# A change to a kernel

A Trainium2 kernel in Tile for eight cores. Each change is traced through the code before it is run; then its result is given, and at the end why.

## The inputs

From the reference program:

~~~python
kernel_name = 'mk_audio_tower_d2_tok_audfeat512_r4_5506f5'
~~~

The reference program's inputs, by name, type and shape, before any split over the cores:

~~~text
x: bfloat16 [64, 375, 128]
L0_tok_g1: bfloat16 [128]
L0_tok_b1: bfloat16 [128]
L0_tok_Wq: bfloat16 [4, 128, 128]
L0_tok_bq: bfloat16 [4, 128]
L0_tok_Wk: bfloat16 [4, 128, 128]
L0_tok_bk: bfloat16 [4, 128]
L0_tok_Wv: bfloat16 [4, 128, 128]
L0_tok_bv: bfloat16 [4, 128]
L0_tok_Wo: bfloat16 [512, 128]
L0_tok_bo: bfloat16 [128]
L0_tok_g2: bfloat16 [128]
L0_tok_b2: bfloat16 [128]
L0_tok_Wf: bfloat16 [128, 128]
L0_tok_bf: bfloat16 [128]
L0_attn_W: bfloat16 [128, 128]
L0_attn_b: bfloat16 [128]
L0_ffn_Ins_tk: bfloat16 [1, 16, 128]
L0_ffn_gate_w: bfloat16 [128, 8]
L0_ffn_expert_w: bfloat16 [8, 128, 128]
L0_ffn_expert_b: bfloat16 [8, 128]
L0_ffn_gamma_w: bfloat16 [8, 128]
L0_ffn_beta_w: bfloat16 [8, 128, 128]
L0_ffn_rmod_w: bfloat16 [128, 8]
L1_ffn_Wg: bfloat16 [128, 8]
L1_ffn_W1: bfloat16 [8, 128, 256]
L1_ffn_b1: bfloat16 [8, 256]
L1_ffn_W2: bfloat16 [8, 256, 128]
L1_ffn_b2: bfloat16 [8, 128]
~~~

## The kernel

This version passes the check below. Parts that the changes do not touch are left out, as marked.

~~~python
import numpy as np
from concourse import mybir
import concourse.bass as bass
A = mybir.ActivationFunctionType
O = mybir.AluOpType
X = mybir.AxisListType.X
f32 = mybir.dt.float32
f16 = mybir.dt.float16
bf16 = mybir.dt.bfloat16
NB = 8
T = 247
P = 124
NF = 124
EPS = 1e-5
def input_shard_spec():
    return {"x": (("core_a", "core_b", "hbm"), None, None)}
def _tables():
    p = np.arange(P)
    f = np.arange(NF)
    dft = np.zeros((P, 2, 2, NF))
    icos = np.zeros((NF, 2, P))
    isin = np.zeros((NF, 2, P))
# ... lines 23 to 36 left out
    t32 = np.concatenate([dft.reshape(P, -1), corr, ctab, oneh], 1).astype(np.float32)
    t16 = np.concatenate([icos.reshape(NF, -1), isin.reshape(NF, -1)], 1).astype(np.float16)
    iota = np.broadcast_to((np.arange(64) + 1.0)[None, :, None], (P, 64, 8))
    iota = np.where(iota > 61, -5.0, iota).reshape(P, 512).astype(np.float16)
    eye = np.eye(128, dtype=np.float32)
    return t32, t16, iota, eye
def kernel(tc, ins, outs):
    nc = tc.nc
    out = outs[0]
    V, S, G, TE = nc.vector, nc.scalar, nc.gpsimd, nc.tensor
    t32, t16, iota_np, eye = _tables()
# ... lines 48 to 50 left out
    d_eye = nc.inline_tensor(eye, name="tabeye")
    with (
        tc.tile_pool(name="const", bufs=1) as cp,
        tc.tile_pool(name="work", bufs=2) as wp,
        tc.psum_pool(name="ps", bufs=8) as pp,
    ):
        zcm = tc.tile_pool(name="prep", bufs=1)
        zp = zcm.__enter__()
        def psum(shape, dt=f32, name="ps"):
            return pp.tile(shape, dt, name=name, tag="ps")
        xk = cp.tile([128, NB, 128], bf16, name="xk")
        xq = cp.tile([P, NB, 2, 128], bf16, name="xq")
        xin = ins["x"]
        for h in range(2):
# ... lines 65 to 70 left out
            for i in range(2):
                nc.sync.dma_start(out=xq[123:124, bs, i, :], in_=xin[bs, 374:375, :].rearrange("b t d -> t b d"))
        ident32 = cp.tile([128, 128], f32, name="ident32")
        nc.scalar.dma_start(out=ident32[:], in_=d_eye[:])
        ident16 = cp.tile([128, 128], f16, name="ident16")
        identb = cp.tile([128, 128], bf16, name="identb")
        V.tensor_copy(ident16[:], ident32[:])
        V.tensor_copy(identb[:], ident32[:])
        def load(name, shape, ap, dt=bf16, eng=None):
            t = zp.tile(shape, dt, name="w_" + name)
            (eng or nc.scalar).dma_start(out=t[:], in_=ap)
            return t
        I = {k[3:] if k.startswith("L0_") else k: ins[k][tuple(slice(None) for _ in ins[k].shape)] for k in ins}
# ... lines 84 to 88 left out
        vecs = zp.tile([128, 16], bf16, name="vecs")
# ... lines 90 to 93 left out
        rows = cp.tile([1, 512], bf16, name="rows")
# ... lines 95 to 98 left out
        tab32 = cp.tile([P, 2 * 2 * NF + 3 * NF], f32, name="tab32")
        nc.sync.dma_start(out=tab32[:], in_=d_t32[:])
        tab16 = cp.tile([P, 2, 2, P], f16, name="tab16")
        nc.sync.dma_start(out=tab16[:].rearrange("p a b c -> p (a b c)"), in_=d_t16[:])
        iota16 = cp.tile([P, 64, 8], f16, name="iota16")
# ... lines 104 to 125 left out
        ones16 = cp.tile([128, 1], f16, name="ones16")
        V.memset(ones16[:], 1.0)
        epsc = cp.tile([128, 1], f32, name="epsc")
        V.memset(epsc[:], EPS)
        v32 = cp.tile([128, 16], f32, name="v32")
        V.tensor_copy(v32[:, 0:12], vecs[:, 0:12])
        g1c, b1c, g2c, b2c = (v32[:, j : j + 1] for j in range(4))
        r32 = cp.tile([1, 512], f32, name="r32")
        V.tensor_copy(r32[:, 0:384], rows[:, 0:384])
        gb32 = cp.tile([128, 128], f32, name="gb32")
        V.tensor_copy(gb32[:], gb[:])
        def trans4(src, name):
            ps = psum([128, 4, 128], bf16)
            for h in range(4):
                TE.transpose(ps[:, h, :], src[:, h, :], identb[:])
            t = zp.tile([128, 4, 128], bf16, name=name)
            S.copy(t[:], ps[:])
            return t
# ... lines 144 to 146 left out
        def sub_row0(dst_hi, dst_lo, full, n, name, row0=None):
            bc = psum([128, n])
            TE.matmul(bc[:], ones1[:, :], full[0:1, :], start=True, stop=True)
            d = (zp if row0 is None or dst_hi is not None else cp).tile([128, n], f32, name=name)
            V.tensor_tensor(out=d[:], in0=full, in1=bc[:], op=O.subtract)
            if row0 is not None:
                V.tensor_copy(d[0:1, :], row0)
            if dst_hi is not None:
                V.tensor_copy(dst_hi, d[:])
                V.tensor_tensor(out=dst_lo, in0=d[:], in1=dst_hi, op=O.subtract)
            return d
        ones1 = cp.tile([1, 128], f32, name="ones1")
        V.memset(ones1[:], 1.0)
        at_hi = cp.tile([128, 4, 128], f16, name="at_hi")
        at_lo = cp.tile([128, 4, 128], f16, name="at_lo")
# ... lines 162 to 164 left out
        at = zp.tile([128, 4, 128], f32, name="at")
        V.tensor_scalar(out=at[:], in0=ps_a[:], scalar1=g1c, scalar2=float(128 ** -0.5), op0=O.mult, op1=O.mult)
        V.tensor_tensor(out=at[:], in0=at[:], in1=gb32[:].unsqueeze(1).broadcast_to([128, 4, 128]), op=O.mult)
        b1b = zp.tile([128, 1], bf16, name="b1b")
        V.tensor_copy(b1b[:], vecs[:, 1:2])
# ... lines 170 to 174 left out
        bqv = zp.tile([128, 8], f32, name="bqv")
        V.tensor_tensor(out=bqv[:], in0=ps_u[:, 0:8], in1=v32[:, 4:12], op=O.add)
        wkT32 = zp.tile([128, 4, 128], f32, name="wkT32")
        S.copy(wkT32[:], wkT[:])
        wo32 = zp.tile([128, 4, 128], f32, name="wo32")
# ... lines 180 to 183 left out
        u = zp.tile([128, 4], f32, name="u")
        V.tensor_scalar(out=u[:], in0=ps_u2[:, 0:4], scalar1=g1c, scalar2=float(128 ** -0.5), op0=O.mult, op1=O.mult)
        at2 = zp.tile([128, 4, 128], f32, name="at2")
# ... lines 187 to 189 left out
        zrow = zp.tile([1, 512], f32, name="zrow")
# ... lines 191 to 193 left out
        vo_hi = cp.tile([128, 4, 128], f16, name="vo_hi")
        vo_lo = cp.tile([128, 4, 128], f16, name="vo_lo")
# ... lines 196 to 198 left out
        vo = zp.tile([128, 4, 128], f32, name="vo")
        V.tensor_scalar(out=vo[:], in0=ps_v[:], scalar1=g1c, scalar2=None, op0=O.mult)
        b1row = zp.tile([1, 128], bf16, name="b1row")
        nc.scalar.dma_start(out=b1row[:], in_=I["tok_b1"].rearrange("(o d) -> o d", o=1))
# ... lines 203 to 205 left out
        crow = zp.tile([1, 128], f32, name="crow")
        V.tensor_tensor(out=crow[:], in0=ps_c[:], in1=r32[:, 0:128], op=O.add)
        V.tensor_tensor(out=crow[:], in0=crow[:], in1=b1row[:], op=O.add)
        crow4 = zp.tile([1, 4, 128], f32, name="crow4")
        V.tensor_scalar(out=crow4[:], in0=crow[:].unsqueeze(1).broadcast_to([1, 4, 128]), scalar1=0.25, scalar2=None, op0=O.mult)
        sub_row0(fl(vo_hi), fl(vo_lo), fl(vo), 512, "vo_d", row0=fl(crow4))
        wf32 = zp.tile([128, 128], f32, name="wf32")
        V.tensor_scalar(out=wf32[:], in0=wf[:], scalar1=g2c, scalar2=None, op0=O.mult)
        wff = zp.tile([128, 128], f32, name="wff")
# ... lines 215 to 217 left out
        frow = zp.tile([1, 128], f32, name="frow")
        V.tensor_tensor(out=frow[:], in0=ps_f[:], in1=r32[:, 128:256], op=O.add)
        wft = sub_row0(None, None, wf32[:], 128, "wft", row0=frow[:])
        aw32 = cp.tile([128, 128], f32, name="aw32")
        S.copy(aw32[:], aw[:])
        abrow = r32[:, 256:384]
        o16 = zp.tile([16, 1], bf16, name="o16")
# ... lines 225 to 227 left out
        imean = zp.tile([128, 1], f32, name="imean")
        V.tensor_copy(imean[:], ps_i[:])
        gmw32 = zp.tile([128, 16], f32, name="gmw32")
        V.tensor_copy(gmw32[:, 0:8], gmw[:])
        V.tensor_copy(gmw32[:, 8:16], rmw[:])
        btw32 = zp.tile([128, 8, 128], f32, name="btw32")
        S.copy(btw32[:], btw[:])
        ps_g = psum([128, 16])
        TE.matmul(ps_g[:], imean[:].broadcast_to([128, 128]), gmw32[:], start=True, stop=True)
        gam = cp.tile([128, 16], f32, name="gam")
        V.tensor_copy(gam[:], ps_g[:])
        we = cp.tile([128, 8, 128], f16, name="we")
        wtmp = zp.tile([128, 8, 128], f32, name="wtmp")
        V.tensor_tensor(out=wtmp[:], in0=ew[:], in1=ew0[:], op=O.subtract)
        V.tensor_tensor(out=we[:], in0=wtmp[:], in1=gam[:, 0:8].unsqueeze(2).broadcast_to([128, 8, 128]), op=O.mult)
        ebt = zp.tile([1, 8, 128], f32, name="ebt")
        V.tensor_tensor(out=ebt[:], in0=ebr[:], in1=gam[0:1, 0:8].unsqueeze(2).broadcast_to([1, 8, 128]), op=O.mult)
# ... lines 245 to 248 left out
        gwt = cp.tile([128, 8], f16, name="gwt")
        V.tensor_tensor(out=gwt[:], in0=gw[:], in1=gw0[:], op=O.subtract)
        V.tensor_copy(gwt[0:1, :], gam[0:1, 8:16])
        wgt = cp.tile([128, 8], f16, name="wgt")
        V.tensor_tensor(out=wgt[:], in0=wg2[:], in1=wg20[:], op=O.subtract)
        w1t = cp.tile([128, 8, 256], f16, name="w1t")
        G.tensor_tensor(out=w1t[:], in0=w1[:], in1=w10[:], op=O.subtract)
        G.tensor_copy(w1t[0:1, :, :], b1r[:])
        w2t = cp.tile([128, 8, 2, 128], f16, name="w2t")
        G.tensor_copy(w2t[:], w2[:])
        b2blk = cp.tile([32, 4, 128], f16, name="b2blk")
        V.memset(b2blk[:], 0.0)
        b2h = zp.tile([8, 128], f16, name="b2h")
        V.tensor_copy(b2h[:], b2t[:])
        for b in range(4):
            nc.sync.dma_start(out=b2blk[8 * b : 8 * b + 8, b, :], in_=b2h[:])
        osb = cp.tile([128, NB, 2, 128], bf16, name="osb")
        V.memset(osb[:], 0.0)
        zcm.__exit__(None, None, None)
        lcm = tc.tile_pool(name="late", bufs=1, reuse_waits="tile")
        lp = lcm.__enter__()
        def ln_stats(srcs, n, parts, name):
            st = wp.tile([128, n, 6], f32, name="st_" + name)
            mv = wp.tile([128, n, 2], f32, name="mv_" + name)
            for j, s in enumerate(srcs):
                V.bn_stats(out=st[:parts[j], j, :], in_=s)
            for j, s in enumerate(srcs):
                V.bn_aggr(out=mv[:parts[j], j, :], in_=st[:parts[j], j, :])
            rs = wp.tile([128, n], f32, name="rs_" + name)
            pm = min(parts)
            lv = wp.tile([128, n], f32, name="lv_" + name)
            if pm == max(parts):
                grp = [(slice(0, n), pm)]
            else:
                k = parts.index(pm)
                grp = [(slice(0, k), parts[0]), (slice(k, n), pm)]
            for sl, p_ in grp:
                S.activation(lv[:p_, sl], mv[:p_, sl, 1], A.Ln, bias=epsc[:p_, :])
                S.activation(rs[:p_, sl], lv[:p_, sl], A.Exp, scale=-0.5)
            return mv, rs
        def apply(eng, o, i, mv, rs, j, p_):
            eng.tensor_scalar(out=o, in0=i, scalar1=mv[:p_, j, 0:1], scalar2=rs[:p_, j : j + 1], op0=O.subtract, op1=O.mult)
        NP = NB // 2
        h4s, x5s, pgs = {}, {}, {}
        def front(u):
# ... lines 294 to 296 left out
            xkh = wp.tile([128, 2, 128], f16, name="xkh")
            xqh = wp.tile([P, 4, 128], f16, name="xqh")
            xg = wp.tile([P, 4, 128], f32, name="xg", tag="fA")
            for j in range(2):
                apply(V, xkh[:, j, :], xk[:, bs[j], :], mv, rs, j, 128)
            for j, (b, i) in enumerate(tiles):
                apply(G, xg[:, j, :], xq[:, bs[b], i, :], mv, rs, 2 + j, P)
            G.tensor_copy(xqh[:], xg[:])
            G.tensor_tensor(out=xg[:], in0=xg[:], in1=gb32[:P, :].unsqueeze(1).broadcast_to([P, 4, 128]), op=O.mult)
            V.memset(xkh[:, :, 0:1], 1.0)
            V.memset(xqh[:, :, 0:1], 1.0)
            pT = psum([128, 2 * 128 + 4 * P], f16)
            for j in range(2):
                TE.transpose(pT[:, j * 128 : j * 128 + 128], xkh[:, j, :], ident16[:])
            for j in range(4):
                TE.transpose(pT[:, 256 + j * P : 256 + (j + 1) * P], xqh[:, j, :], ident16[:P, :P])
            xT = wp.tile([128, 2 * 128 + 4 * P], f16, name="xT")
            V.tensor_copy(xT[:], pT[:])
            xkT = xT[:, 0:256]
            xqT = xT[:, 256:].rearrange("p (b t) -> p b t", b=2)
            KT = wp.tile([128, 4, 2, 128], f16, name="KT")
            for hp in range(2):
# ... lines 319 to 324 left out
            Vs = wp.tile([128, 2, 512], f16, name="Vs")
# ... lines 326 to 330 left out
            nm = wp.tile([P, 4, 4], bf16, name="nm")
# ... lines 332 to 335 left out
            E = wp.tile([128, 2, 4, 2 * P], f16, name="E")
            for b in range(2):
                for hp in range(2):
                    ps = psum([128, 2, 2 * P])
                    for h2 in range(2):
                        h = 2 * hp + h2
                        TE.matmul(ps[:, h2, :], KT[:, h, b, :], xqT[:, b, :], start=True, stop=False, skip_group_check=True)
                        for i in range(2):
                            TE.matmul(
                                ps[:, h2, i * P : i * P + P],
                                nm[:, 2 * b + i, h : h + 1].broadcast_to([P, 128]),
                                identb[:P, :P], start=False, stop=(i == 1), skip_group_check=True,
                            )
                    S.activation(E[:, b, 2 * hp : 2 * hp + 2, :], ps[:], A.Exp)
            psz = psum([P, 4, 128])
            pss = psum([P, 4, 4])
            zs = wp.tile([P, 4, 4, 128], f16, name="zs")
            rz = wp.tile([P, 4, 4], f32, name="rz")
            pso = []
            for j, (b, i) in enumerate(tiles):
                ps = psum([P, 4, 128])
                for h in range(4):
                    e = E[:, b, h, i * P : i * P + P]
                    TE.matmul(ps[:, h, :], e, Vs[:, b, h * 128 : h * 128 + 128], start=True, stop=True)
                    TE.matmul(pss[:, j, h : h + 1], e, ones16[:], start=True, stop=True)
                V.reciprocal(rz[:, j, :], pss[:, j, :])
                V.tensor_tensor(out=zs[:, j, :, :], in0=ps[:], in1=rz[:, j, :].unsqueeze(2).broadcast_to([P, 4, 128]), op=O.mult)
            for j in range(4):
                TE.matmul(psz[:, j, :], ident32[:P, :P], xg[:, j, :], start=True, stop=False)
                for h in range(4):
                    TE.matmul(psz[:, j, :], ident16[:P, :P], zs[:, j, h, :], start=False, stop=(h == 3))
            mv, rs = ln_stats([psz[:, j, :] for j in range(4)], 4, [P] * 4, "z")
            z = wp.tile([P, 4, 128], f32, name="z", tag="fB")
            for j in range(4):
                apply(V, z[:, j, :], psz[:, j, :], mv, rs, j, P)
            V.memset(z[:, :, 0:1], 1.0)
            pT = psum([128, 4 * P])
            for j in range(4):
                TE.transpose(pT[:, j * P : j * P + P], z[:, j, :], ident32[:P, :P])
            zT = wp.tile([128, 4, P], f32, name="zT")
# ... lines 376 to 379 left out
            h = wp.tile([P, 4, 128], f32, name="h")
            S.copy(h[:], psh[:])
            mv, rs = ln_stats([h[:, j, :] for j in range(4)], 4, [P] * 4, "a")
            x2 = wp.tile([P, 4, 128], f32, name="x2", tag="fA")
            for j in range(4):
                apply(V, x2[:, j, :], h[:, j, :], mv, rs, j, P)
            hx = wp.tile([P, 4, 128], f32, name="hx", tag="fB")
            G.tensor_tensor(out=hx[:], in0=h[:], in1=x2[:], op=O.add)
            psf = psum([128, 2, 2 * NF])
            for b in range(2):
                for i in range(2):
                    TE.matmul(psf[:, b, :], x2[:, 2 * b + i, :], dft[:, i, :], start=(i == 0), stop=(i == 1))
            xf = wp.tile([128, 2, 2, NF], f32, name="xf")
# ... lines 393 to 399 left out
            pw = wp.tile([NF, 2], f32, name="pw")
            mm = wp.tile([NF, 2], f32, name="mm")
            psc = psum([NF, 2, NF])
            for b in range(2):
                junk = wp.tile([NF, 256], f16, name="junk")
                S.activation(junk[:], psq[:, b, :, :], A.Square, accum_out=pw[:, b : b + 1])
                TE.matmul(psc[:, b, :], pw[:, b : b + 1].broadcast_to([NF, NF]), corrt, start=True, stop=True)
            sq = wp.tile([NF, 2, 2, 128], f16, name="sq")
            for b in range(2):
                t8 = wp.tile([NF, 8], f32, name="t8")
                V.max(out=t8[:], in_=psc[:, b, :])
                junk2 = wp.tile([NF, NF], f32, name="junk2")
                V.scalar_tensor_tensor(out=junk2[:], in0=psc[:, b, :], scalar=t8[:, 3:4], in1=ctab, op0=O.is_ge, op1=O.mult, accum_out=mm[:, b : b + 1])
                V.tensor_scalar(out=sq[:, b, :, :], in0=psq[:, b, :, :], scalar1=mm[:, b : b + 1], scalar2=None, op0=O.mult)
            pc = psum([P, 4, 128])
# ... lines 415 to 417 left out
            h2 = wp.tile([P, 4, 128], f32, name="h2")
            V.tensor_tensor(out=h2[:], in0=pc[:], in1=hx[:], op=O.add)
            mv, rs = ln_stats([h2[:, j, :] for j in range(4)], 4, [P] * 4, "b")
            x3 = wp.tile([P, 4, 128], f16, name="x3")
            for j in range(4):
                apply(G, x3[:, j, :], h2[:, j, :], mv, rs, j, P)
            V.memset(x3[:, :, 0:1], 1.0)
            pT = psum([128, 4, P], f16)
            for j in range(4):
                TE.transpose(pT[:, j, :], x3[:, j, :], ident16[:P, :P])
            x3T = wp.tile([128, 4, P], f16, name="x3T")
# ... lines 429 to 432 left out
            t84 = wp.tile([P, 4, 8], f32, name="t84")
            for j in range(4):
                V.max(out=t84[:, j, :], in_=psl[:, j, :])
            lg = wp.tile([P, 4, 8], f32, name="lg")
            V.tensor_tensor(out=lg[:], in0=psl[:], in1=t84[:, :, 0:1].broadcast_to([P, 4, 8]), op=O.subtract)
            mk = wp.tile([P, 4, 8], f32, name="mk")
            V.tensor_tensor(out=mk[:], in0=psl[:], in1=t84[:, :, 1:2].broadcast_to([P, 4, 8]), op=O.is_ge)
            ex = wp.tile([P, 4, 8], f32, name="ex")
            S.activation(ex[:], lg[:], A.Exp)
            sm = wp.tile([P, 4], f32, name="sm")
            V.tensor_reduce(out=sm[:], in_=ex[:], op=O.add, axis=X)
            V.reciprocal(sm[:], sm[:])
            V.tensor_tensor(out=ex[:], in0=ex[:], in1=mk[:], op=O.mult)
            cb = wp.tile([P, 4, 8], f32, name="cb")
            V.tensor_tensor(out=cb[:], in0=ex[:], in1=sm[:].unsqueeze(2).broadcast_to([P, 4, 8]), op=O.mult)
            pse = psum([P, 4, 128])
            for j in range(4):
                eo = wp.tile([P, 8, 128], f16, name="eo")
                for q in range(2):
                    ps = psum([P, 4, 128])
                    TE.matmul(ps[:], x3T[:, j, :], we[:, 4 * q : 4 * q + 4, :], start=True, stop=True)
                    if q == 0 or j % 2 == 0:
                        V.tensor_tensor(out=eo[:, 4 * q : 4 * q + 4, :], in0=ps[:], in1=cb[:, j, 4 * q : 4 * q + 4].unsqueeze(2).broadcast_to([P, 4, 128]), op=O.mult)
                    else:
                        for k in range(4):
                            S.activation(eo[:, 4 * q + k, :], ps[:, k, :], A.Copy, scale=cb[:, j, 4 * q + k : 4 * q + k + 1])
                for e in range(8):
                    TE.matmul(pse[:, j, :], ident16[:P, :P], eo[:, e, :], start=(e == 0), stop=(e == 7))
            h3 = wp.tile([P, 4, 128], f32, name="h3")
            V.tensor_tensor(out=h3[:], in0=pse[:], in1=h2[:], op=O.add)
            mv, rs = ln_stats([h3[:, j, :] for j in range(4)], 4, [P] * 4, "c")
            x4 = wp.tile([P, 4, 128], f16, name="x4")
# ... lines 465 to 469 left out
            x4T = wp.tile([128, 2, 2 * P], f16, name="x4T")
            S.copy(x4T[:].rearrange("p a b -> p (a b)"), pT[:].rearrange("p a b -> p (a b)"))
            E4 = wp.tile([P, 2, 2, 2 * P], f16, name="E4")
            nm4 = wp.tile([P, 4], bf16, name="nm4")
# ... lines 474 to 498 left out
            r4 = wp.tile([P, 4], f32, name="r4")
            V.reciprocal(r4[:], psm[:])
            h4 = wp.tile([P, 4, 128], f32, name="h4", bufs=4)
# ... lines 502 to 504 left out
            x5 = wp.tile([P, 4, 128], f16, name="x5", bufs=4)
            for j in range(4):
                apply(G, x5[:, j, :], h4[:, j, :], mv, rs, j, P)
            V.memset(x5[:, :, 0:1], 1.0)
            pT = psum([128, 4, P], f16)
            for j in range(4):
                TE.transpose(pT[:, j, :], x5[:, j, :], ident16[:P, :P])
            x5T = wp.tile([128, 4, P], f16, name="x5T")
# ... lines 513 to 516 left out
            mx = wp.tile([P, 4], f32, name="mx")
            V.tensor_reduce(out=mx[:], in_=psl[:], op=O.max, axis=X)
            lg = wp.tile([P, 4, 8], f32, name="lg5")
            V.tensor_tensor(out=lg[:], in0=psl[:], in1=mx[:].unsqueeze(2).broadcast_to([P, 4, 8]), op=O.subtract)
            S.activation(lg[:], lg[:], A.Exp)
            sm = wp.tile([P, 4], f32, name="sm5")
            V.tensor_reduce(out=sm[:], in_=lg[:], op=O.add, axis=X)
            V.reciprocal(sm[:], sm[:])
            g = u // 2
            if g not in pgs:
                pgs[g] = wp.tile([P, 2, 4, 8], f32, name="pg")
            pg = pgs[g]
            b0 = 2 * (u % 2)
            V.tensor_tensor(
                out=pg[:, :, b0 : b0 + 2, :].rearrange("p i b e -> p b i e"),
                in0=lg[:].rearrange("p (b i) e -> p b i e", b=2),
                in1=sm[:].rearrange("p (b i) -> p b i", b=2).unsqueeze(3).broadcast_to([P, 2, 2, 8]), op=O.mult)
            h4s[u], x5s[u] = h4, x5
        def select(g):
            pg = pgs[g]
            ps = psum([32, 2 * P])
            for i in range(2):
                TE.transpose(ps[:, i * P : i * P + P], pg[:, i, :, :].rearrange("p b e -> p (b e)"), ident32[:P, :P])
            pT = lp.tile([32, 2 * P], f32, name="pTs", bufs=2)
            S.copy(pT[:], ps[:])
            wk_ = lp.tile([32, T], f32, name="wksel", bufs=2)
            t8 = lp.tile([32, 8], f32, name="t8sel", bufs=2)
            cur = pT[:, 0:T]
            for r in range(8):
                V.max(out=t8[:], in_=cur)
                if r < 7:
                    V.match_replace(out=wk_[:], in_to_replace=t8[:], in_values=cur, imm_value=-1.0)
                    cur = wk_[:]
            mk = lp.tile([32, T], f32, name="mksel", bufs=2)
            V.tensor_scalar(out=mk[:], in0=pT[:, 0:T], scalar1=t8[:, 4:5], scalar2=None, op0=O.is_ge)
            gm = lp.tile([32, 2 * P], f16, name="gmsel", bufs=2)
            V.memset(gm[:], 0.0)
            V.tensor_tensor(out=gm[:, 0:T], in0=mk[:], in1=pT[:, 0:T], op=O.mult)
            cs = lp.tile([32, T], f32, name="cssel", bufs=2)
            V.tensor_tensor_scan(out=cs[:], data0=mk[:], data1=mk[:], initial=0.0, op0=O.add, op1=O.bypass)
            pos = lp.tile([32, 2 * P], f32, name="possel", bufs=2)
            V.memset(pos[:], 0.0)
            V.tensor_tensor(out=pos[:, 0:T], in0=cs[:], in1=mk[:], op=O.mult)
            ps = psum([P, 2, 32])
            for i in range(2):
                TE.transpose(ps[:, i, :], pos[:, i * P : i * P + P], ident32[:32, :32])
            posT = lp.tile([P, 2, 4, 8], f16, name="posT", bufs=2)
            V.tensor_copy(posT[:].rearrange("p a b c -> p a (b c)"), ps[:])
            p16 = lp.tile([P, 2, 4, 8], f16, name="p16", bufs=2)
            V.tensor_copy(p16[:], pg[:])
            return posT, p16, gm
        def back(u, posT, p16, gm):
            x5, h4 = x5s[u], h4s[u]
            sel = lp.tile([P, 2, 2, 64, 8], f16, name="sel", bufs=2)
            selT = lp.tile([128, 2, 2, 4, P], f16, name="selT", bufs=2)
            exT = lp.tile([128, 2, 8, 64], f16, name="exT", bufs=2)
            gcol = lp.tile([128, 2, 4], f32, name="gcol", bufs=2)
            for b in range(2):
                lb = 2 * (u % 2) + b
                for i in range(2):
                    V.tensor_tensor(out=sel[:, b, i, :, :], in0=posT[:, i, lb, :].unsqueeze(1).broadcast_to([P, 64, 8]), in1=iota16[:], op=O.is_equal)
                ps = psum([128, 8, 64])
                for i in range(2):
                    TE.matmul(ps[:], x5[:, 2 * b + i, :], sel[:, b, i, :, :].rearrange("p j e -> p e j"), start=(i == 0), stop=(i == 1))
                S.copy(exT[:, b, :, :], ps[:])
                psg = psum([128, 4])
                for ep in range(4):
                    for e2 in range(2):
                        e = 2 * ep + e2
                        for i in range(2):
                            TE.matmul(psg[64 * e2 : 64 * e2 + 64, ep : ep + 1], sel[:, b, i, :, e], p16[:, i, lb, e : e + 1], start=(i == 0), stop=(i == 1))
                V.tensor_copy(gcol[:, b, :], psg[:])
                for i in range(2):
                    ps = psum([128, 4, P], f16)
                    for ep in range(4):
                        for e2 in range(2):
                            TE.transpose(ps[64 * e2 : 64 * e2 + 64, ep, :], sel[:, b, i, :, 2 * ep + e2], ident16[:P, :P])
                    V.tensor_copy(selT[:, b, i, :, :], ps[:])
            hm = lp.tile([128, 16, 2, 64], f16, name="hm", bufs=2)
            for q in range(4):
                ps = psum([128, 4, 2, 64])
                for k in range(4):
                    e, ft = (4 * q + k) // 2, k % 2
                    TE.matmul(ps[:, k, :, :], w1t[:, e, ft * 128 : ft * 128 + 128], exT[:, :, e, :], start=True, stop=True)
                S.activation(hm[:, 4 * q : 4 * q + 4, :, :], ps[:], A.Gelu)
            pso = psum([P, 4, 128])
            for b in range(2):
                lb = 2 * (u % 2) + b
                ps = psum([128, 4, 128])
                for ep in range(4):
                    for e2 in range(2):
                        e = 2 * ep + e2
                        for ft in range(2):
                            TE.matmul(ps[64 * e2 : 64 * e2 + 64, ep, :], hm[:, 2 * e + ft, b, :], w2t[:, e, ft, :], start=(ft == 0), stop=(ft == 1))
                og = lp.tile([128, 4, 128], f16, name="og", bufs=2)
                V.tensor_tensor(out=og[:], in0=ps[:], in1=gcol[:, b, :].unsqueeze(2).broadcast_to([128, 4, 128]), op=O.mult)
                for i in range(2):
                    j = 2 * b + i
                    for ep in range(4):
                        TE.matmul(pso[:, j, :], selT[:, b, i, ep, :], og[:, ep, :], start=(ep == 0), stop=False)
                    TE.matmul(pso[:, j, :], gm[:, i * P : i * P + P], b2blk[:, lb, :], start=False, stop=True)
            V.tensor_tensor(out=osb[:P, 2 * u : 2 * u + 2, :, :].rearrange("p b i d -> p (b i) d"), in0=pso[:], in1=h4[:], op=O.add)
        for g in range(2):
            front(2 * g)
            front(2 * g + 1)
            sel_ = select(g)
            back(2 * g, *sel_)
            back(2 * g + 1, *sel_)
        every = lp.tile([128, 8, NB * 256], bf16, name="every")
        with tc.collective(replica_groups=[list(range(8))], shared_outs=[every[:]], sems=1) as cc:
            (recv,) = cc.sems
            cc.remote_dma_broadcast_einops(every[:], osb[:].rearrange("p b i d -> p (b i d)"), remote_sem=recv, repeat="R p f -> S p R f")
            cc.wait_inc(recv, 16, acquire=[every[:]])
        ev = every[:].rearrange("p r (b f) -> p (r b) f", b=NB)
        for q in range(4):
            rb = slice(16 * q, 16 * q + 16)
            eng = nc.sync if q % 2 == 0 else nc.scalar
            eng.dma_start(out=out[rb, 0:246, :].rearrange("b (p i) d -> p b (i d)", i=2), in_=ev[:123, rb, :])
            eng.dma_start(out=out[rb, 246:247, :].rearrange("b t d -> t b d"), in_=ev[123:124, rb, 0:128])
        lcm.__exit__(None, None, None)
~~~

## The check

Each version is built for the chip and then run in the instruction-level simulator with its race detector on. The run must end, and the outputs must be finite and agree with the reference within bounds. A version can fail by a data race, a semaphore race, a deadlock, NaN or inf, wrong values, a read of memory that it has not written, or a refusal by the build. The simulator fills memory that was never written with NaN and refuses most reads of bytes that still belong to an earlier tile. Tile gives a tile its slot at its first write; tiles of one tag take their slots in the order in which the code first writes them, while other ready work may be reordered; a deadlock over slots is found when the kernel is built.

## Change 1, to the kernel above

~~~diff
--- before.py
+++ after.py
@@ -38,7 +38,9 @@
     t16 = np.concatenate([icos.reshape(NF, -1), isin.reshape(NF, -1)], 1).astype(np.float16)
     iota = np.broadcast_to((np.arange(64) + 1.0)[None, :, None], (P, 64, 8))
     iota = np.where(iota > 61, -5.0, iota).reshape(P, 512).astype(np.float16)
-    eye = np.eye(128, dtype=np.float32)
+    jj = np.arange(128) % 64 + 1.0
+    jj = np.where(jj > 61, -5.0, jj)
+    eye = np.concatenate([np.eye(128), jj[:, None], np.zeros((128, 3))], 1).astype(np.float32)
     return t32, t16, iota, eye
 def kernel(tc, ins, outs):
     nc = tc.nc
@@ -53,11 +55,13 @@
         tc.tile_pool(name="const", bufs=1) as cp,
         tc.tile_pool(name="work", bufs=2) as wp,
         tc.psum_pool(name="ps", bufs=8) as pp,
+        tc.tile_pool(name="dram", bufs=4, space=bass.MemoryType.DRAM) as dp,
     ):
         zcm = tc.tile_pool(name="prep", bufs=1)
         zp = zcm.__enter__()
         def psum(shape, dt=f32, name="ps"):
             return pp.tile(shape, dt, name=name, tag="ps")
+        S.preload_act_table_set("natural_log_exp_and_others")
         xk = cp.tile([128, NB, 128], bf16, name="xk")
         xq = cp.tile([P, NB, 2, 128], bf16, name="xq")
         xin = ins["x"]
@@ -70,12 +74,14 @@
             )
             for i in range(2):
                 nc.sync.dma_start(out=xq[123:124, bs, i, :], in_=xin[bs, 374:375, :].rearrange("b t d -> t b d"))
-        ident32 = cp.tile([128, 128], f32, name="ident32")
-        nc.scalar.dma_start(out=ident32[:], in_=d_eye[:])
+        idj = cp.tile([128, 132], f32, name="idj")
+        nc.scalar.dma_start(out=idj[:], in_=d_eye[:])
+        ident32 = idj[:, 0:128]
+        jcol = idj[:, 128:129]
         ident16 = cp.tile([128, 128], f16, name="ident16")
         identb = cp.tile([128, 128], bf16, name="identb")
-        V.tensor_copy(ident16[:], ident32[:])
-        V.tensor_copy(identb[:], ident32[:])
+        V.tensor_copy(ident16[:], ident32)
+        V.tensor_copy(identb[:], ident32)
         def load(name, shape, ap, dt=bf16, eng=None):
             t = zp.tile(shape, dt, name="w_" + name)
             (eng or nc.scalar).dma_start(out=t[:], in_=ap)
@@ -125,6 +131,10 @@
         onehT = tab32[0:1, 6 * NF : 7 * NF]
         ones16 = cp.tile([128, 1], f16, name="ones16")
         V.memset(ones16[:], 1.0)
+        zblk = cp.tile([128, 8, 8], f16, name="zblk")
+        V.memset(zblk[:], 0.0)
+        for j in range(8):
+            V.memset(zblk[:, j, j : j + 1], 1.0)
         epsc = cp.tile([128, 1], f32, name="epsc")
         V.memset(epsc[:], EPS)
         v32 = cp.tile([128, 16], f32, name="v32")
@@ -162,7 +172,7 @@
         ps_a = psum([128, 4, 128])
         for h in range(4):
             TE.matmul(ps_a[:, h, :], wkT[:, h, :], wqT[:, h, :], start=True, stop=True)
-        at = zp.tile([128, 4, 128], f32, name="at")
+        at = zp.tile([128, 4, 128], f32, name="at", tag="t2k")
         V.tensor_scalar(out=at[:], in0=ps_a[:], scalar1=g1c, scalar2=float(128 ** -0.5), op0=O.mult, op1=O.mult)
         V.tensor_tensor(out=at[:], in0=at[:], in1=gb32[:].unsqueeze(1).broadcast_to([128, 4, 128]), op=O.mult)
         b1b = zp.tile([128, 1], bf16, name="b1b")
@@ -196,7 +206,7 @@
         ps_v = psum([128, 4, 128])
         for h in range(4):
             TE.matmul(ps_v[:, h, :], wvT[:, h, :], wo[:, h, :], start=True, stop=True)
-        vo = zp.tile([128, 4, 128], f32, name="vo")
+        vo = zp.tile([128, 4, 128], f32, name="vo", tag="t2k")
         V.tensor_scalar(out=vo[:], in0=ps_v[:], scalar1=g1c, scalar2=None, op0=O.mult)
         b1row = zp.tile([1, 128], bf16, name="b1row")
         nc.scalar.dma_start(out=b1row[:], in_=I["tok_b1"].rearrange("(o d) -> o d", o=1))
@@ -230,14 +240,14 @@
         gmw32 = zp.tile([128, 16], f32, name="gmw32")
         V.tensor_copy(gmw32[:, 0:8], gmw[:])
         V.tensor_copy(gmw32[:, 8:16], rmw[:])
-        btw32 = zp.tile([128, 8, 128], f32, name="btw32")
+        btw32 = zp.tile([128, 8, 128], f32, name="btw32", tag="t4k")
         S.copy(btw32[:], btw[:])
         ps_g = psum([128, 16])
         TE.matmul(ps_g[:], imean[:].broadcast_to([128, 128]), gmw32[:], start=True, stop=True)
         gam = cp.tile([128, 16], f32, name="gam")
         V.tensor_copy(gam[:], ps_g[:])
         we = cp.tile([128, 8, 128], f16, name="we")
-        wtmp = zp.tile([128, 8, 128], f32, name="wtmp")
+        wtmp = zp.tile([128, 8, 128], f32, name="wtmp", tag="t4k")
         V.tensor_tensor(out=wtmp[:], in0=ew[:], in1=ew0[:], op=O.subtract)
         V.tensor_tensor(out=we[:], in0=wtmp[:], in1=gam[:, 0:8].unsqueeze(2).broadcast_to([128, 8, 128]), op=O.mult)
         ebt = zp.tile([1, 8, 128], f32, name="ebt")
@@ -256,14 +266,17 @@
         G.tensor_copy(w1t[0:1, :, :], b1r[:])
         w2t = cp.tile([128, 8, 2, 128], f16, name="w2t")
         G.tensor_copy(w2t[:], w2[:])
-        b2blk = cp.tile([32, 4, 128], f16, name="b2blk")
+        b2blk = cp.tile([64, 8, 128], f16, name="b2blk")
         V.memset(b2blk[:], 0.0)
         b2h = zp.tile([8, 128], f16, name="b2h")
         V.tensor_copy(b2h[:], b2t[:])
-        for b in range(4):
+        for b in range(8):
             nc.sync.dma_start(out=b2blk[8 * b : 8 * b + 8, b, :], in_=b2h[:])
-        osb = cp.tile([128, NB, 2, 128], bf16, name="osb")
-        V.memset(osb[:], 0.0)
+        osb = []
+        for u in range(NB // 2):
+            t = cp.tile([128, 2, 2, 128], bf16, name=f"osb{u}")
+            G.memset(t[96:128, :, :, :], 0.0)
+            osb.append(t)
         zcm.__exit__(None, None, None)
         lcm = tc.tile_pool(name="late", bufs=1, reuse_waits="tile")
         lp = lcm.__enter__()
@@ -289,7 +302,8 @@
         def apply(eng, o, i, mv, rs, j, p_):
             eng.tensor_scalar(out=o, in0=i, scalar1=mv[:p_, j, 0:1], scalar2=rs[:p_, j : j + 1], op0=O.subtract, op1=O.mult)
         NP = NB // 2
-        h4s, x5s, pgs = {}, {}, {}
+        h4s, x5s = {}, {}
+        pg = cp.tile([P, 2, NB, 8], f32, name="pg")
         def front(u):
             bs = [2 * u, 2 * u + 1]
             tiles = [(b, i) for b in range(2) for i in range(2)]
@@ -303,15 +317,15 @@
                 apply(G, xg[:, j, :], xq[:, bs[b], i, :], mv, rs, 2 + j, P)
             G.tensor_copy(xqh[:], xg[:])
             G.tensor_tensor(out=xg[:], in0=xg[:], in1=gb32[:P, :].unsqueeze(1).broadcast_to([P, 4, 128]), op=O.mult)
-            V.memset(xkh[:, :, 0:1], 1.0)
-            V.memset(xqh[:, :, 0:1], 1.0)
+            G.memset(xkh[:, :, 0:1], 1.0)
+            G.memset(xqh[:, :, 0:1], 1.0)
             pT = psum([128, 2 * 128 + 4 * P], f16)
             for j in range(2):
                 TE.transpose(pT[:, j * 128 : j * 128 + 128], xkh[:, j, :], ident16[:])
             for j in range(4):
                 TE.transpose(pT[:, 256 + j * P : 256 + (j + 1) * P], xqh[:, j, :], ident16[:P, :P])
             xT = wp.tile([128, 2 * 128 + 4 * P], f16, name="xT")
-            V.tensor_copy(xT[:], pT[:])
+            S.copy(xT[:], pT[:])
             xkT = xT[:, 0:256]
             xqT = xT[:, 256:].rearrange("p (b t) -> p b t", b=2)
             KT = wp.tile([128, 4, 2, 128], f16, name="KT")
@@ -347,28 +361,32 @@
                                 identb[:P, :P], start=False, stop=(i == 1), skip_group_check=True,
                             )
                     S.activation(E[:, b, 2 * hp : 2 * hp + 2, :], ps[:], A.Exp)
+            pss = psum([8, 2 * P])
+            for b in range(2):
+                for h in range(4):
+                    k = 4 * b + h
+                    TE.matmul(pss[:], zblk[:, k, :], E[:, b, h, :], start=(k == 0), stop=(k == 7))
+            rT = wp.tile([8, 2 * P], f16, name="rT")
+            with nc.allow_low_precision(reason="fp16 softmax scale"):
+                V.reciprocal(rT[:], pss[:])
+            rB = wp.tile([128, 8, 2 * P], f16, name="rB")
+            rD = dp.tile([8, 2 * P], f16, name="rD")
+            nc.sync.dma_start(out=rD[:], in_=rT[:])
+            nc.sync.dma_start(out=rB[:], in_=rD[:].partition_broadcast(128))
             psz = psum([P, 4, 128])
-            pss = psum([P, 4, 4])
-            zs = wp.tile([P, 4, 4, 128], f16, name="zs")
-            rz = wp.tile([P, 4, 4], f32, name="rz")
-            pso = []
+            for b in range(2):
+                V.tensor_tensor(out=E[:, b, :, :], in0=E[:, b, :, :], in1=rB[:, 4 * b : 4 * b + 4, :], op=O.mult)
             for j, (b, i) in enumerate(tiles):
-                ps = psum([P, 4, 128])
-                for h in range(4):
-                    e = E[:, b, h, i * P : i * P + P]
-                    TE.matmul(ps[:, h, :], e, Vs[:, b, h * 128 : h * 128 + 128], start=True, stop=True)
-                    TE.matmul(pss[:, j, h : h + 1], e, ones16[:], start=True, stop=True)
-                V.reciprocal(rz[:, j, :], pss[:, j, :])
-                V.tensor_tensor(out=zs[:, j, :, :], in0=ps[:], in1=rz[:, j, :].unsqueeze(2).broadcast_to([P, 4, 128]), op=O.mult)
-            for j in range(4):
                 TE.matmul(psz[:, j, :], ident32[:P, :P], xg[:, j, :], start=True, stop=False)
                 for h in range(4):
-                    TE.matmul(psz[:, j, :], ident16[:P, :P], zs[:, j, h, :], start=False, stop=(h == 3))
+                    TE.matmul(psz[:, j, :], E[:, b, h, i * P : i * P + P], Vs[:, b, h * 128 : h * 128 + 128], start=False, stop=(h == 3))
             mv, rs = ln_stats([psz[:, j, :] for j in range(4)], 4, [P] * 4, "z")
             z = wp.tile([P, 4, 128], f32, name="z", tag="fB")
-            for j in range(4):
-                apply(V, z[:, j, :], psz[:, j, :], mv, rs, j, P)
-            V.memset(z[:, :, 0:1], 1.0)
+            nb = wp.tile([P, 4], f32, name="nbz")
+            V.scalar_tensor_tensor(out=nb[:], in0=mv[:P, :, 0], scalar=-1.0, in1=rs[:P, :], op0=O.mult, op1=O.mult)
+            for j in range(4):
+                S.activation(z[:, j, :], psz[:, j, :], A.Identity, bias=nb[:, j : j + 1], scale=rs[:P, j : j + 1])
+            G.memset(z[:, :, 0:1], 1.0)
             pT = psum([128, 4 * P])
             for j in range(4):
                 TE.transpose(pT[:, j * P : j * P + P], z[:, j, :], ident32[:P, :P])
@@ -382,7 +400,7 @@
             mv, rs = ln_stats([h[:, j, :] for j in range(4)], 4, [P] * 4, "a")
             x2 = wp.tile([P, 4, 128], f32, name="x2", tag="fA")
             for j in range(4):
-                apply(V, x2[:, j, :], h[:, j, :], mv, rs, j, P)
+                apply(G, x2[:, j, :], h[:, j, :], mv, rs, j, P)
             hx = wp.tile([P, 4, 128], f32, name="hx", tag="fB")
             G.tensor_tensor(out=hx[:], in0=h[:], in1=x2[:], op=O.add)
             psf = psum([128, 2, 2 * NF])
@@ -410,7 +428,7 @@
                 V.max(out=t8[:], in_=psc[:, b, :])
                 junk2 = wp.tile([NF, NF], f32, name="junk2")
                 V.scalar_tensor_tensor(out=junk2[:], in0=psc[:, b, :], scalar=t8[:, 3:4], in1=ctab, op0=O.is_ge, op1=O.mult, accum_out=mm[:, b : b + 1])
-                V.tensor_scalar(out=sq[:, b, :, :], in0=psq[:, b, :, :], scalar1=mm[:, b : b + 1], scalar2=None, op0=O.mult)
+                S.activation(sq[:, b, :, :], psq[:, b, :, :], A.Copy, scale=mm[:, b : b + 1])
             pc = psum([P, 4, 128])
             for j, (b, i) in enumerate(tiles):
                 for c in range(2):
@@ -421,7 +439,7 @@
             x3 = wp.tile([P, 4, 128], f16, name="x3")
             for j in range(4):
                 apply(G, x3[:, j, :], h2[:, j, :], mv, rs, j, P)
-            V.memset(x3[:, :, 0:1], 1.0)
+            G.memset(x3[:, :, 0:1], 1.0)
             pT = psum([128, 4, P], f16)
             for j in range(4):
                 TE.transpose(pT[:, j, :], x3[:, j, :], ident16[:P, :P])
@@ -443,21 +461,24 @@
             V.tensor_reduce(out=sm[:], in_=ex[:], op=O.add, axis=X)
             V.reciprocal(sm[:], sm[:])
             V.tensor_tensor(out=ex[:], in0=ex[:], in1=mk[:], op=O.mult)
-            cb = wp.tile([P, 4, 8], f32, name="cb")
-            V.tensor_tensor(out=cb[:], in0=ex[:], in1=sm[:].unsqueeze(2).broadcast_to([P, 4, 8]), op=O.mult)
+            cb = wp.tile([P, 8, 4], f32, name="cb")
+            V.tensor_tensor(out=cb[:].rearrange("p e j -> p j e"), in0=ex[:], in1=sm[:].unsqueeze(2).broadcast_to([P, 4, 8]), op=O.mult)
+            psb = psum([32, P])
+            TE.transpose(psb[:], cb[:].rearrange("p e j -> p (e j)"), ident32[:P, :P])
+            cT = wp.tile([32, P], f16, name="cT")
+            S.copy(cT[:], psb[:])
+            cB = wp.tile([128, 8, 4 * P], f16, name="cB")
+            cD = dp.tile([32, P], f16, name="cD")
+            nc.sync.dma_start(out=cD[:], in_=cT[:])
+            nc.sync.dma_start(out=cB[:].rearrange("p e (j q) -> p (e j) q", j=4), in_=cD[:].partition_broadcast(128))
+            x3f = x3T[:].rearrange("p j q -> p (j q)")
+            for q in range(2):
+                cq = cB[:, 4 * q : 4 * q + 4, :]
+                V.tensor_tensor(out=cq, in0=x3f.unsqueeze(1).broadcast_to([128, 4, 4 * P]), in1=cq, op=O.mult)
             pse = psum([P, 4, 128])
             for j in range(4):
-                eo = wp.tile([P, 8, 128], f16, name="eo")
-                for q in range(2):
-                    ps = psum([P, 4, 128])
-                    TE.matmul(ps[:], x3T[:, j, :], we[:, 4 * q : 4 * q + 4, :], start=True, stop=True)
-                    if q == 0 or j % 2 == 0:
-                        V.tensor_tensor(out=eo[:, 4 * q : 4 * q + 4, :], in0=ps[:], in1=cb[:, j, 4 * q : 4 * q + 4].unsqueeze(2).broadcast_to([P, 4, 128]), op=O.mult)
-                    else:
-                        for k in range(4):
-                            S.activation(eo[:, 4 * q + k, :], ps[:, k, :], A.Copy, scale=cb[:, j, 4 * q + k : 4 * q + k + 1])
                 for e in range(8):
-                    TE.matmul(pse[:, j, :], ident16[:P, :P], eo[:, e, :], start=(e == 0), stop=(e == 7))
+                    TE.matmul(pse[:, j, :], cB[:, e, j * P : j * P + P], we[:, e, :], start=(e == 0), stop=(e == 7))
             h3 = wp.tile([P, 4, 128], f32, name="h3")
             V.tensor_tensor(out=h3[:], in0=pse[:], in1=h2[:], op=O.add)
             mv, rs = ln_stats([h3[:, j, :] for j in range(4)], 4, [P] * 4, "c")
@@ -505,7 +526,7 @@
             x5 = wp.tile([P, 4, 128], f16, name="x5", bufs=4)
             for j in range(4):
                 apply(G, x5[:, j, :], h4[:, j, :], mv, rs, j, P)
-            V.memset(x5[:, :, 0:1], 1.0)
+            G.memset(x5[:, :, 0:1], 1.0)
             pT = psum([128, 4, P], f16)
             for j in range(4):
                 TE.transpose(pT[:, j, :], x5[:, j, :], ident16[:P, :P])
@@ -522,57 +543,64 @@
             sm = wp.tile([P, 4], f32, name="sm5")
             V.tensor_reduce(out=sm[:], in_=lg[:], op=O.add, axis=X)
             V.reciprocal(sm[:], sm[:])
-            g = u // 2
-            if g not in pgs:
-                pgs[g] = wp.tile([P, 2, 4, 8], f32, name="pg")
-            pg = pgs[g]
-            b0 = 2 * (u % 2)
+            b0 = 2 * u
             V.tensor_tensor(
                 out=pg[:, :, b0 : b0 + 2, :].rearrange("p i b e -> p b i e"),
                 in0=lg[:].rearrange("p (b i) e -> p b i e", b=2),
                 in1=sm[:].rearrange("p (b i) -> p b i", b=2).unsqueeze(3).broadcast_to([P, 2, 2, 8]), op=O.mult)
             h4s[u], x5s[u] = h4, x5
-        def select(g):
-            pg = pgs[g]
-            ps = psum([32, 2 * P])
+        def select():
+            ps = psum([64, 2 * P])
             for i in range(2):
                 TE.transpose(ps[:, i * P : i * P + P], pg[:, i, :, :].rearrange("p b e -> p (b e)"), ident32[:P, :P])
-            pT = lp.tile([32, 2 * P], f32, name="pTs", bufs=2)
+            pT = lp.tile([64, 2 * P], f32, name="pTs")
             S.copy(pT[:], ps[:])
-            wk_ = lp.tile([32, T], f32, name="wksel", bufs=2)
-            t8 = lp.tile([32, 8], f32, name="t8sel", bufs=2)
+            wk_ = lp.tile([64, T], f32, name="wksel")
+            t8 = lp.tile([64, 8], f32, name="t8sel")
             cur = pT[:, 0:T]
             for r in range(8):
                 V.max(out=t8[:], in_=cur)
                 if r < 7:
                     V.match_replace(out=wk_[:], in_to_replace=t8[:], in_values=cur, imm_value=-1.0)
                     cur = wk_[:]
-            mk = lp.tile([32, T], f32, name="mksel", bufs=2)
+            mk = lp.tile([64, T], f32, name="mksel")
             V.tensor_scalar(out=mk[:], in0=pT[:, 0:T], scalar1=t8[:, 4:5], scalar2=None, op0=O.is_ge)
-            gm = lp.tile([32, 2 * P], f16, name="gmsel", bufs=2)
-            V.memset(gm[:], 0.0)
+            cs = lp.tile([64, T], f32, name="cssel")
+            V.tensor_tensor_scan(out=cs[:], data0=mk[:], data1=mk[:], initial=0.0, op0=O.add, op1=O.bypass)
+            pos = lp.tile([64, 2 * P], f32, name="possel")
+            V.memset(pos[:, T : T + 1], 0.0)
+            V.tensor_tensor(out=pos[:, 0:T], in0=cs[:], in1=mk[:], op=O.mult)
+            pos16 = lp.tile([64, 2 * P], f16, name="pos16")
+            V.tensor_copy(pos16[:], pos[:])
+            posD = dp.tile([64, 2 * P], f16, name="posD")
+            nc.sync.dma_start(out=posD[:], in_=pos16[:])
+            posB = []
+            for u in range(NP):
+                t = lp.tile([128, 2, 4, 2 * P], f16, name="posB", bufs=2)
+                for e2 in range(2):
+                    nc.sync.dma_start(
+                        out=t[64 * e2 : 64 * e2 + 64, :, :, :].rearrange("p b e q -> p (b e) q"),
+                        in_=posD[16 * u + e2 : 16 * u + 16 : 2, :].partition_broadcast(64))
+                posB.append(t)
+            ps = psum([P, 2, 64])
+            for i in range(2):
+                TE.transpose(ps[:, i, :], pos[:, i * P : i * P + P], ident32[:64, :64])
+            posT = lp.tile([P, 2, NB, 8], f16, name="posT")
+            V.tensor_copy(posT[:].rearrange("p a b c -> p a (b c)"), ps[:])
+            p16 = lp.tile([P, 2, NB, 8], f16, name="p16")
+            G.tensor_copy(p16[:], pg[:])
+            gm = lp.tile([64, 2 * P], f16, name="gmsel")
+            V.memset(gm[:, T : T + 1], 0.0)
             V.tensor_tensor(out=gm[:, 0:T], in0=mk[:], in1=pT[:, 0:T], op=O.mult)
-            cs = lp.tile([32, T], f32, name="cssel", bufs=2)
-            V.tensor_tensor_scan(out=cs[:], data0=mk[:], data1=mk[:], initial=0.0, op0=O.add, op1=O.bypass)
-            pos = lp.tile([32, 2 * P], f32, name="possel", bufs=2)
-            V.memset(pos[:], 0.0)
-            V.tensor_tensor(out=pos[:, 0:T], in0=cs[:], in1=mk[:], op=O.mult)
-            ps = psum([P, 2, 32])
-            for i in range(2):
-                TE.transpose(ps[:, i, :], pos[:, i * P : i * P + P], ident32[:32, :32])
-            posT = lp.tile([P, 2, 4, 8], f16, name="posT", bufs=2)
-            V.tensor_copy(posT[:].rearrange("p a b c -> p a (b c)"), ps[:])
-            p16 = lp.tile([P, 2, 4, 8], f16, name="p16", bufs=2)
-            V.tensor_copy(p16[:], pg[:])
-            return posT, p16, gm
-        def back(u, posT, p16, gm):
+            return posT, p16, gm, posB
+        def back(u, posT, p16, gm, posB):
             x5, h4 = x5s[u], h4s[u]
             sel = lp.tile([P, 2, 2, 64, 8], f16, name="sel", bufs=2)
-            selT = lp.tile([128, 2, 2, 4, P], f16, name="selT", bufs=2)
+            selT = lp.tile([128, 2, 4, 2 * P], f16, name="selT", bufs=2)
             exT = lp.tile([128, 2, 8, 64], f16, name="exT", bufs=2)
             gcol = lp.tile([128, 2, 4], f32, name="gcol", bufs=2)
             for b in range(2):
-                lb = 2 * (u % 2) + b
+                lb = 2 * u + b
                 for i in range(2):
                     V.tensor_tensor(out=sel[:, b, i, :, :], in0=posT[:, i, lb, :].unsqueeze(1).broadcast_to([P, 64, 8]), in1=iota16[:], op=O.is_equal)
                 ps = psum([128, 8, 64])
@@ -586,12 +614,7 @@
                         for i in range(2):
                             TE.matmul(psg[64 * e2 : 64 * e2 + 64, ep : ep + 1], sel[:, b, i, :, e], p16[:, i, lb, e : e + 1], start=(i == 0), stop=(i == 1))
                 V.tensor_copy(gcol[:, b, :], psg[:])
-                for i in range(2):
-                    ps = psum([128, 4, P], f16)
-                    for ep in range(4):
-                        for e2 in range(2):
-                            TE.transpose(ps[64 * e2 : 64 * e2 + 64, ep, :], sel[:, b, i, :, 2 * ep + e2], ident16[:P, :P])
-                    V.tensor_copy(selT[:, b, i, :, :], ps[:])
+                V.tensor_scalar(out=selT[:, b, :, :], in0=posB[u][:, b, :, :], scalar1=jcol, scalar2=None, op0=O.is_equal)
             hm = lp.tile([128, 16, 2, 64], f16, name="hm", bufs=2)
             for q in range(4):
                 ps = psum([128, 4, 2, 64])
@@ -601,7 +624,7 @@
                 S.activation(hm[:, 4 * q : 4 * q + 4, :, :], ps[:], A.Gelu)
             pso = psum([P, 4, 128])
             for b in range(2):
-                lb = 2 * (u % 2) + b
+                lb = 2 * u + b
                 ps = psum([128, 4, 128])
                 for ep in range(4):
                     for e2 in range(2):
@@ -613,24 +636,23 @@
                 for i in range(2):
                     j = 2 * b + i
                     for ep in range(4):
-                        TE.matmul(pso[:, j, :], selT[:, b, i, ep, :], og[:, ep, :], start=(ep == 0), stop=False)
+                        TE.matmul(pso[:, j, :], selT[:, b, ep, i * P : i * P + P], og[:, ep, :], start=(ep == 0), stop=False)
                     TE.matmul(pso[:, j, :], gm[:, i * P : i * P + P], b2blk[:, lb, :], start=False, stop=True)
-            V.tensor_tensor(out=osb[:P, 2 * u : 2 * u + 2, :, :].rearrange("p b i d -> p (b i) d"), in0=pso[:], in1=h4[:], op=O.add)
-        for g in range(2):
-            front(2 * g)
-            front(2 * g + 1)
-            sel_ = select(g)
-            back(2 * g, *sel_)
-            back(2 * g + 1, *sel_)
-        every = lp.tile([128, 8, NB * 256], bf16, name="every")
-        with tc.collective(replica_groups=[list(range(8))], shared_outs=[every[:]], sems=1) as cc:
-            (recv,) = cc.sems
-            cc.remote_dma_broadcast_einops(every[:], osb[:].rearrange("p b i d -> p (b i d)"), remote_sem=recv, repeat="R p f -> S p R f")
-            cc.wait_inc(recv, 16, acquire=[every[:]])
-        ev = every[:].rearrange("p r (b f) -> p (r b) f", b=NB)
-        for q in range(4):
-            rb = slice(16 * q, 16 * q + 16)
-            eng = nc.sync if q % 2 == 0 else nc.scalar
-            eng.dma_start(out=out[rb, 0:246, :].rearrange("b (p i) d -> p b (i d)", i=2), in_=ev[:123, rb, :])
-            eng.dma_start(out=out[rb, 246:247, :].rearrange("b t d -> t b d"), in_=ev[123:124, rb, 0:128])
+            V.tensor_tensor(out=osb[u][:P, :, :, :].rearrange("p b i d -> p (b i) d"), in0=pso[:], in1=h4[:], op=O.add)
+        for u in range(NP):
+            front(u)
+        sel_ = select()
+        every = [nc.dram_tensor(f"every{u}", [8, 128, 512], bf16) for u in range(NP)]
+        for u in range(NP):
+            back(u, *sel_)
+            with tc.collective(replica_groups=[list(range(8))], shared_outs=[every[u][:]], sems=1) as cc:
+                (recv,) = cc.sems
+                inc = cc.remote_dma_broadcast_einops(every[u][:], osb[u][:].rearrange("p b i d -> p (b i d)"), remote_sem=recv, repeat="R p f -> S R p f")
+                cc.wait_inc(recv, inc if isinstance(inc, int) else 16, acquire=[every[u][:]])
+            for b in range(2):
+                lb = 2 * u + b
+                orow = out[lb : 64 : 8, :, :]
+                eng = nc.sync if b == 0 else nc.scalar
+                eng.dma_start(out=orow[:, 0:246, :].rearrange("r (p i) d -> p r (i d)", i=2), in_=every[u][:, :123, 256 * b : 256 * b + 256].rearrange("r p f -> p r f"))
+                eng.dma_start(out=orow[:, 246:247, :].rearrange("r t d -> t r d"), in_=every[u][:, 123:124, 256 * b : 256 * b + 128].rearrange("r p f -> p r f"))
         lcm.__exit__(None, None, None)
~~~

### Trace

1. The hunks, in order.
 - `_tables`: `eye` grows to [128,132]; column 128 is `jj`. (`_tables` is partly left out.)
 - DRAM pool `dp` (bufs=4) and a table preload.
 - `idj` replaces `ident32`, which becomes an access pattern; `jcol` is column 128.
 - `zblk` [128,8,8].
 - Tags `t2k` (`at`, `vo`) and `t4k` (`btw32`, `wtmp`) in `prep`, bufs=1.
 - `b2blk` [64,8,128]; `osb` becomes four tiles [128,2,2,128].
 - `pg` becomes one const tile [P,2,8,8].
 - `front`: several memsets and applies go to GpSimd, several copies to ScalarE. Softmax sums go into `pss` [8,248]; `rT`, `rD`, `rB` scale `E` in place. Experts go through `cT`, `cD`, `cB`.
 - `select` covers 64 rows; `posD` and four `posB` tiles (bufs=2). `back` builds `selT` by comparison.
 - Tail: four DRAM tensors `every{u}` [8,128,512], four collectives, stores per u.

2. `idj` is filled by one DMA of 132 columns. `ident32[:P, :P]` and `ident32[:64, :64]` slice inside columns 0 to 127. `jcol` is 1..61 on partitions 0 to 60, -5 on 61 to 63, and the same on 64 to 127. It holds what `iota16` holds per j. Closed.

3. Does sharing `t2k` or `t4k` lock up? `vo` must wait for the readers of `at`. `wtmp` must wait for the readers of `btw32`. Part of those readers is left out (lines 170-174, 187-189, 245-248), so nothing is claimed about them. In the printed lines, `wtmp` feeds `we` and nothing printed makes a reader of `btw32` wait on `wtmp`. No cycle is shown.

4. Softmax. For k=0, `zblk[:, 0, :]` has ones in column 0, so the matmul adds the key sum of E[:,0,0,:] to row 0 of `pss` and zeros to the other rows. k=5 is b=1, h=1, row 5. k=7 carries the stop. One bank, 248 × 4 = 992 B, with one start at k=0. `rB[:, 4b:4b+4, :]` reads rows 4b+h, the same numbering.
 `rT` is written whole before `rD`, `rD` before `rB`, and Tile orders those transfers. `E` is multiplied in place after the `pss` matmuls have read it, a tracked hazard. Is fp16 enough for the reciprocal? The shift `nm` comes from left-out lines 332-335, so its bound is not established here. The build flag for low precision is given.

5. `psz`: for each j a fp32 identity start, then four fp16 matmuls, stop at h=3. The Trainium skill's PSUM page says a first matmul clears the written bits of the whole bank, not the data. Group j is finished before j+1 starts, so earlier partial sums are already final. Closed.
 `z` uses `nb` = -mean·rs with scale rs, which is (x-mean)·rs. ScalarE reads PSUM legally. The GpSimd instructions in the changed lines write `xkh`, `xqh`, `z`, `x2`, `x3`, `x5`, `p16`, `osb`, all SBUF. `h` is an SBUF tile, so `apply(G, x2...)` is legal.

6. Experts. `cb` [P,8,4] is transposed to row 4e+j. `cB` viewed as (e j) q places row 4e+j at column block j of expert e. The lhsT `cB[:, e, j*P:j*P+P]` is [128,124] and `we[:, e, :]` is [128,128]. For e=7, j=3 the columns are 372 to 495, the end of 4P=496. All of `cB` is written by the broadcast before the in-place product. Closed.

7. `select`. Row 8·lb+e. For u=0, e2=0 the slice 0:16:2 gives rows 0,2,..,14, eight rows for (b e) of 2×4. For u=3, e2=1 it is 49:64:2, rows 49..63. Row 16u+8b+2ep+e2 is expert 2ep+e2 of batch 2u+b, agreeing with `sel`. `pos` is written in columns 0 to 246 and column 247; `gm` likewise. No unwritten byte.

8. Do four `posB` tiles in two slots deadlock? u=2 waits for `back(0)` to read `posB[0]`. `back(0)` needs `posB[0]`, `posT`, `p16`, `gm`, none of which needs `posB[2]`. Other ready work may go past it. `h4` and `x5` have four slots for four fronts. No cycle.

9. `gm` [64,124] against `b2blk[:, lb, :]` [64,128] contracts 64 rows; the eight DMAs fill rows 8b..8b+7 after the memset. `osb[u]`: rows 96 to 127 are zeroed and 0 to 123 then written, so 124 to 127 are defined. Space: `lp` loses `every`, 8×2048×2 = 32768 B, while `work` gains about 2×(3968+496+7936-4096-2048) = 12512 B. No overrun follows.

10. The collective. Before: `every` was [128,8,2048], and `repeat="R p f -> S p R f"` sent source p f, with R ranks, to destination p R f: p=128, R=8, f=2048. The shapes agree with the string.
 After: `nc.dram_tensor(f"every{u}", [8, 128, 512], bf16)`, while the string is still `"R p f -> S p R f"`. Source `osb[u]` gives p=128, f=512, and eight replicas give R=8. The destination must then be [128,8,512], but it is [8,128,512]. Axis 0 would make p=8 against 128; axis 1 would make R=128 against 8.

11. Could the layout still be intended? The reads answer: `every[u][:, :123, ...]` with `rearrange("r p f -> p r f")` takes axis 0 as rank. A matching string would end in R p f. So string and tensor disagree for every u from 0 to 3, with no line that reorders the axes. If the call binds axis names to sizes, it is refused while building. If it took only the flat bytes, the element for (p,r) would lie at (8p+r)·512 and be read at (128r+p)·512, a finite permutation of the output. Which one is builder behaviour; an einops-style pattern fixes sizes by name, so a refusal is the more likely.

12. The wait: `inc if isinstance(inc, int) else 16`, one semaphore per collective. The old constant 16 served one broadcast, and each new collective has one. The stores follow the wait through `acquire`.

13. Ranking: the axis mismatch of step 10 is met on every schedule and before any run. Wrong values are the fallback if sizes are not compared. The open points of steps 3 and 4 are weaker. The forecast is a refusal at the first broadcast.

Verdict before the run: the build refuses it (chance of passing: 9 in 100).

### Result

The version passed the check.

## Why change 1 passed

A near version was refused by the build:

~~~text
ValueError: Not enough space for pool "late" with 83.6875 kb per partition, max_allocated=0 in MemoryType.SB. There was 61.125 kb per partition left
Pool allocated at kernel.py:317
~~~

From that version to this one (the hunks that bear on the fault; 3 others are left out):

~~~diff
--- before.py
+++ after.py
@@ -568,11 +573,13 @@
             pos16 = lp.tile([64, 2 * P], f16, name="pos16")
             V.tensor_copy(pos16[:], pos[:])
+            posD = dp.tile([64, 2 * P], f16, name="posD")
+            nc.sync.dma_start(out=posD[:], in_=pos16[:])
             posB = []
             for u in range(NP):
-                t = lp.tile([128, 2, 4, 2 * P], f16, name=f"posB{u}")
-                for b in range(2):
-                    r0 = 8 * (2 * u + b)
-                    for e2 in range(2):
-                        nc.sync.dma_start(out=t[64 * e2 : 64 * e2 + 64, b, :, :], in_=pos16[r0 + e2 : r0 + 8 : 2, :].partition_broadcast(64))
+                t = lp.tile([128, 2, 4, 2 * P], f16, name="posB", bufs=2)
+                for e2 in range(2):
+                    nc.sync.dma_start(
+                        out=t[64 * e2 : 64 * e2 + 64, :, :, :].rearrange("p b e q -> p (b e) q"),
+                        in_=posD[16 * u + e2 : 16 * u + 16 : 2, :].partition_broadcast(64))
                 posB.append(t)
             ps = psum([P, 2, 64])
@@ -636,16 +643,16 @@
             front(u)
         sel_ = select()
-        every = [lp.tile([128, 8, 512], bf16, name=f"every{u}") for u in range(NP)]
+        every = [nc.dram_tensor(f"every{u}", [8, 128, 512], bf16) for u in range(NP)]
         for u in range(NP):
             back(u, *sel_)
             with tc.collective(replica_groups=[list(range(8))], shared_outs=[every[u][:]], sems=1) as cc:
                 (recv,) = cc.sems
-                cc.remote_dma_broadcast_einops(every[u][:], osb[u][:].rearrange("p b i d -> p (b i d)"), remote_sem=recv, repeat="R p f -> S p R f")
-                cc.wait_inc(recv, 16, acquire=[every[u][:]])
+                inc = cc.remote_dma_broadcast_einops(every[u][:], osb[u][:].rearrange("p b i d -> p (b i d)"), remote_sem=recv, repeat="R p f -> S R p f")
+                cc.wait_inc(recv, inc if isinstance(inc, int) else 16, acquire=[every[u][:]])
             for b in range(2):
                 lb = 2 * u + b
                 orow = out[lb : 64 : 8, :, :]
                 eng = nc.sync if b == 0 else nc.scalar
-                eng.dma_start(out=orow[:, 0:246, :].rearrange("r (p i) d -> p r (i d)", i=2), in_=every[u][:123, :, 256 * b : 256 * b + 256])
-                eng.dma_start(out=orow[:, 246:247, :].rearrange("r t d -> t r d"), in_=every[u][123:124, :, 256 * b : 256 * b + 128])
+                eng.dma_start(out=orow[:, 0:246, :].rearrange("r (p i) d -> p r (i d)", i=2), in_=every[u][:, :123, 256 * b : 256 * b + 256].rearrange("r p f -> p r f"))
+                eng.dma_start(out=orow[:, 246:247, :].rearrange("r t d -> t r d"), in_=every[u][:, 123:124, 256 * b : 256 * b + 128].rearrange("r p f -> p r f"))
         lcm.__exit__(None, None, None)
~~~

The near version broke on space in "late". The rule comes from the message: the pool must fit the per-partition bytes left when it opens. The near version asked for 83.6875 KiB with 61.125 KiB left.

Two differing places account for that. `every` was four `lp` tiles of 8 × 512 × 2 = 8,192 B, 32 KiB together; here it is `nc.dram_tensor(f"every{u}", [8, 128, 512], bf16)`. `posB` was four tiles of 2 × 4 × 248 × 2 = 3,968 B; here `name="posB", bufs=2` keeps two, saving 7.75 KiB. The pool falls to 43.9375 KiB, 17.1875 KiB below the near version's limit; the printed `lp` shapes of this version, each padded to 32 B, sum to the same figure.

Two slots for four tiles do not lock: `posB[2]` waits for the reads in `back(0)`, which needs nothing from it.

The DRAM tensor puts rank first. The near diff prints this version's string as `"R p f -> S R p f"`: [8, 128, 512], read back with `rearrange("r p f -> p r f")`. The declared count makes later reads of `every[u]` wait, through `acquire=`, so the four stores of each u follow all eight pushes.

`posD` also avoids an SBUF source whose later dim walks partitions, which the DMA page says mis-addresses; the near version's such read was not run.

On a chip. No chip run of this version is shown, and a pass in the simulator leaves that open.

The trace in hindsight. Step 10 is false. It tested the new tensor against `"R p f -> S p R f"`, the layout of the old SBUF `every`. This version's string, as the near diff prints it, is `"R p f -> S R p f"`, which gives [8, 128, 512] for R=8, p=128, f=512. The shape and the later `rearrange("r p f -> p r f")` already agreed on rank first. Step 11 built the refusal, and its fallback permutation, on the same misreading; step 13 ranked it first.

Step 9 closed space without a total. It counted the 32,768 B taken from `lp` but not the two slots of `posB`, and its 12,512 B for `work` omits `cT`, `nbz`, `rz` and `pg`: the raw change is 2 × (12,664 − 6,464) = 12,400 B. The printed `lp` shapes sum to about 44 KiB, enough to show where the pressure lay.

Step 8's finding on the slots holds. Step 12 is right that the stores follow through `acquire`; it left unsaid that the declaration itself holds no engine and holds back later accesses to `every[u]`.

To carry over. When a collective's buffer moves from SBUF to DRAM, match the axis order of the `repeat` string, the tensor's shape and the reading rearrange, taking the string from the new line; add up the late pool from its tiles and `bufs`.
